# A change to a kernel

A Trainium2 kernel in raw Bass. Each change is traced through the code before it is run; then its result is given, and at the end why.

## The kernel

This version passes the check below. Parts that the changes do not touch are left out, as marked.

~~~python
from contextlib import ExitStack
import numpy as np
import concourse.bass as bass
import concourse.mybir as mybir
from concourse.alu_op_type import AluOpType as ALU
F32 = mybir.dt.float32
I32 = mybir.dt.int32
ACT = mybir.ActivationFunctionType
AX = mybir.AxisListType
P = 128
N_NODES = 3125
N_EDGES = 103125
MUL_S, MUL_V = 64, 32
D_VEC = 3 * MUL_V
D = MUL_S + D_VEC
TILES = -(-N_NODES // P)
NODES_PAD = TILES * P
# ... lines 18 to 24 stand in the diff
NB0, NB1 = 8, 10
REC = NB0 + NB1 + 4
SH = NB0 + NB1
NH0, NH1 = 64, 100
COPIES = 4
ACC_ROWS = NODES_PAD + P
EPS = 1e-5
BANK = 512
AVG = 0.25
def build(nc, t_in, out):
    ctx = ExitStack()
    with ctx:
        def sb(name, shape, dt=F32):
            return ctx.enter_context(nc.sbuf_tensor(name, shape, dt))
        def sem(name):
            return ctx.enter_context(nc.semaphore(name))
        psum = ctx.enter_context(nc.psum_tensor("psum", [P, 8, BANK], F32))
        X = sb("X", [P, TILES, D])
        skip = sb("skip", [P, TILES, D])
        sums = sb("sums", [P, COPIES, TILES, D])
        stage = sb("stage", [P, GROUP, D])
        xTs = sb("xTs", [MUL_S, GROUP, P])
        xTv = sb("xTv", [D_VEC, GROUP, P])
        table_rows = sb("table_rows", [P, GROUP, D])
        stat = sb("stat", [P, 6, TILES])
        ident = sb("ident", [P, P])
        before_mask = sb("before_mask", [P, P])
        dump_row = sb("dump_row", [P, 1])
        dump_row_i = sb("dump_row_i", [P, 1], I32)
        node_vec = sb("node_vec", [P, TILES])
        gains = sb("gains", [P, D - 2 * MUL_V])
        rec = sb("rec", [P, RING, PAIR, REC])
        key = sb("key", [P, RING, PAIR, 2], I32)
        target = sb("target", [P, RING, PAIR])
        gath = sb("gath", [P, RING, PAIR, D])
        recT = sb("recT", [PAIR * REC, 2, P])
        hidA = sb("hidA", [P, 2, PAIR * P])
        hidB = sb("hidB", [P, 2, P])
# ... lines 63 to 75 stand in the diff
        acc = [[nc.dram_tensor(f"acc{n}_{c}", [ACC_ROWS, D], F32, kind="Internal").ap() for c in range(COPIES)]
               for n in range(2)]
        loaded, zeroed = sem("loaded"), sem("zeroed")
        const, scaled = sem("const"), sem("scaled")
        with nc.Block() as block:
            @block.sync
            def _(sp):
                sp.dma_start(X[:, :, :], t_in["x"].rearrange("(t p) d -> p t d", p=P)).then_inc(loaded, 16)
                sp.dma_start(node_vec[:, :], t_in["node_vec"]).then_inc(loaded, 16)
                sp.dma_start(gains[:, :], t_in["gains"].unsqueeze(0).broadcast_to([P, MUL_S + MUL_V])).then_inc(loaded, 16)
                for k in WEIGHTS:
                    sp.dma_start(w[k][:, :], t_in[k]).then_inc(loaded, 16)
                sp.wait_ge(loaded, 16 * (3 + len(WEIGHTS)))
            @block.gpsimd
            def _(pool):
                pool.memset(ident[:, :], 0.0).then_inc(const, 1)
                pool.memset(before_mask[:, :], 1.0).then_inc(const, 1)
                pool.iota(dump_row_i[:, :], pattern=[[0, 1]], base=NODES_PAD, channel_multiplier=1).then_inc(const, 1)
                pool.wait_ge(const, 3)
                pool.affine_select(out=ident[:, :], in_=ident[:, :], compare_op=ALU.not_equal, fill=1.0, base=0,
                                   pattern=[[-1, P]], channel_multiplier=1).then_inc(const, 1)
                pool.affine_select(out=before_mask[:, :], in_=before_mask[:, :], compare_op=ALU.is_gt, fill=0.0,
                                   base=0, pattern=[[-1, P]], channel_multiplier=1).then_inc(const, 1)
            @block.vector
            def _(dve):
                dve.wait_ge(const, 5)
                dve.tensor_copy(dump_row[:, :], dump_row_i[:, :]).then_inc(const, 1)
                dve.memset(sums[:, 0, :, :], 0.0).then_inc(scaled, 1)
                dve.memset(sums[:, 1, 0, :], 0.0).then_inc(scaled, 1)
                dve.wait_ge(loaded, 16 * (3 + len(WEIGHTS)))
                for k, lo, hi, f in SCALES:
                    dve.tensor_scalar(w[k][lo:hi, :], w[k][lo:hi, :], f, None, ALU.mult).then_inc(scaled, 1)
            @block.scalar
            def _(act):
                act.wait_ge(scaled, 2)
                for n in range(2):
                    for c in range(COPIES):
                        act.dma_start(acc[n][c].rearrange("(p r) d -> p (r d)", p=P),
                                      sums[:, 0:2, :, :].rearrange("p c t d -> p (c t d)")[:, 0:ACC_ROWS // P * D],
                                      ).then_inc(zeroed, 16)
                act.wait_ge(zeroed, 16 * 2 * COPIES)
        for layer in range(2):
            node_projection(nc, layer, sem, psum, X, skip, stage, xTs, xTv, table_rows, ident, node_vec, w,
                            table[layer])
            edge_layer(nc, layer, sem, psum, t_in, rec, key, target, gath, recT, hidA, hidB, outer, sw, mid, midT,
                       same, junk, before, dump, dest, msg, msg_sum, before_mask, dump_row, ident, w,
                       table[layer], acc[layer])
            finish_layer(nc, layer, sem, X, skip, sums, stat, gains, node_vec, acc[layer], out)
def node_projection(nc, layer, sem, psum, X, skip, stage, xTs, xTv, table_rows, ident, node_vec, w, table):
    flat = psum[:, :, :].rearrange("p b c -> p (b c)")
    staged, turned, taken = sem(f"n{layer}_staged"), sem(f"n{layer}_turned"), sem(f"n{layer}_taken")
    projected, evacuated, stored = sem(f"n{layer}_projected"), sem(f"n{layer}_evacuated"), sem(f"n{layer}_stored")
    OUT = 3
# ... lines 129 to 132 left out
    with nc.Block() as block:
        @block.vector
        def _(dve):
            with dve.Fori(0, groups) as g:
                dve.wait_ge(turned, g)
                dve.tensor_copy(stage[:, :, :], X[:, bass.ds(g * GROUP, GROUP), :]).then_inc(staged, 1)
                dve.wait_ge(turned, g + 1)
                dve.tensor_copy(xTv[:, :, :].rearrange("k t n -> k (t n)"),
                                flat[0:D_VEC, 2 * BANK:2 * BANK + GROUP * P]).then_inc(taken, 1)
                dve.wait_ge(projected, g + 1)
                if layer == 0:
                    dve.wait_ge(evacuated, g * per_group + 2)
                dve.tensor_copy(skip[:, bass.ds(g * GROUP, GROUP), :], results[:, :, D:2 * D]).then_inc(evacuated, 1)
                if layer == 1:
                    a = node_vec[:, bass.ds(g * GROUP, GROUP)].unsqueeze(2).broadcast_to([P, GROUP, D])
                    dve.wait_ge(stored, 16 * g)
                    dve.tensor_tensor(table_rows[:, :, :], results[:, :, 0:D], a, ALU.mult).then_inc(evacuated, 2)
        @block.tensor
        def _(pe):
            with pe.Fori(0, groups) as g:
                pe.wait_ge(staged, g + 1)
                pe.wait_ge(evacuated, g * per_group)
                for k in range(GROUP):
                    pe.transpose(flat[0:D_VEC, 2 * BANK + k * P:2 * BANK + (k + 1) * P], stage[:, k, MUL_S:D], ident[:, :])
                    mm = pe.transpose(flat[0:MUL_S, k * P:(k + 1) * P], stage[:, k, 0:MUL_S], ident[:, :])
                mm.then_inc(turned, 1)
                pe.wait_ge(taken, 2 * g + 2)
                for k in range(GROUP):
                    for half in range(2):
                        ws = w[f"node_s{layer}"][:, half * MUL_S:(half + 1) * MUL_S]
                        wv = w[f"node_v{layer}"][:, half * D_VEC:(half + 1) * D_VEC]
                        pe.matmul(psum[:, OUT + k, half * D:half * D + MUL_S], xTs[:, k, :], ws, start=True, stop=True)
                        mm = pe.matmul(psum[:, OUT + k, half * D + MUL_S:(half + 1) * D], xTv[:, k, :], wv,
                                       start=True, stop=True)
                mm.then_inc(projected, 1)
        @block.scalar
        def _(act):
            with act.Fori(0, groups) as g:
                act.wait_ge(turned, g + 1)
                act.activation(xTs[:, :, :].rearrange("k t n -> k (t n)"), flat[0:MUL_S, 0:GROUP * P],
                               ACT.Copy).then_inc(taken, 1)
                if layer == 0:
                    act.wait_ge(projected, g + 1)
                    act.wait_ge(stored, 16 * g)
                    act.activation(table_rows[:, :, :], results[:, :, 0:D], ACT.Copy).then_inc(evacuated, 2)
        @block.sync
        def _(sp):
            with sp.Fori(0, groups) as g:
                sp.wait_ge(evacuated, g * per_group + per_group)
                sp.dma_start(table_v[:, bass.ds(g * GROUP, GROUP), :], table_rows[:, :, :]).then_inc(stored, 16)
            sp.wait_ge(stored, 16 * groups)
def edge_layer(nc, layer, sem, psum, t_in, rec, key, target, gath, recT, hidA, hidB, outer, sw, mid, midT,
               same, junk, before, dump, dest, msg, msg_sum, before_mask, dump_row, ident, w, table, acc):
    L0 = layer == 0
    gather_col, scatter_col = (1, 0) if L0 else (0, 1)
    hidden = NH0 if L0 else NH1
# ... lines 189 to 194 stand in the diff
    rows_v = t_in["rec"].rearrange("(s p j) f -> s p (j f)", p=P, j=PAIR)
    keys_v = t_in["keys"].rearrange("(s p j) f -> s p (j f)", p=P, j=PAIR)
    def name(what):
        return sem(f"e{layer}_{what}")
    edges_loaded = [name(f"edges_loaded{u}") for u in range(RING)]
    gathered = [name(f"gathered{u}") for u in range(RING)]
# ... lines 201 to 207 stand in the diff
    pool_turns = name("pool_turns")
    ps_turn = psum[:, 0, :]
    ps_hA = psum[:, 1, 0:PAIR * P]
    ps_hB = psum[:, 1, PAIR * P:PAIR * P + P]
    ps_w = [psum[:, 2 + b, 0:PAIR * n_w].rearrange("p (j n) -> p j n", j=PAIR) for b in range(2)]
    ps_mid = [psum[:, 4 + j, :].rearrange("p (k e) -> p k e", k=4) for j in range(PAIR)]
    ps_msg = psum[:, 6, 0:PAIR * D].rearrange("p (j d) -> p j d", j=PAIR)
    ps_sum = psum[:, 7, 0:PAIR * D].rearrange("p (j d) -> p j d", j=PAIR)
    def ahead(r, u, k):
        return r + (u + k) // RING, (u + k) % RING
    def exists(r, u):
# ... lines 219 to 224 stand in the diff
                turn(r, u)
# ... lines 226 to 233 stand in the diff
        return mid[:, b, :, 96:n_mid].rearrange("p j (c n) -> p j c n", c=3)
    with nc.Block() as block:
        @block.sync
        def _(sp):
# ... lines 238 to 244 stand in the diff
                             keys_v[bass.ds(s, 1), :, :].rearrange("s p f -> (s p) f")).then_inc(edges_loaded[u], 16)
            for u in range(RING):
                load(0, u)
            with sp.Fori(1, ROUNDS) as r:
                for u in range(RING):
                    load(r, u)
        @block.gpsimd
        def _(pool):
            def gather(r, u):
# ... lines 254 to 260 stand in the diff
                        gath[:, u, j, :], None, table,
                        bass.IndirectOffsetOnAxis(ap=key[:, u, j, gather_col:gather_col + 1], axis=0),
                    ).then_inc(gathered[u], 16)
            def scatter(r, u):
                s = RING * r + u
                pool.wait_ge(sum_ready, s + 1)
                pool.wait_ge(dest_ready, s + 1)
# ... lines 268 to 274 stand in the diff
                    pool.indirect_dma_start(
                        acc[c], bass.IndirectOffsetOnAxis(ap=dest[:, u, j:j + 1], axis=0),
                        msg_sum[:, u % 2, j, :], None, compute_op=ALU.add,
                    ).then_inc(scattered[c], 16)
# ... lines 279 to 286 stand in the diff
        @block.tensor
        def _(pe):
            def turn_edges(r, u):
                s = RING * r + u
                pe.wait_ge(edges_loaded[u], 32 * r + 32)
                if not_first(r, u, 1):
                    pe.wait_ge(same_ready, s)
                pe.wait_ge(target_ready, s + 1)
                for j in range(PAIR):
                    pe.transpose(ps_turn[:, P * (1 + j):P * (2 + j)], target[:, u, j:j + 1].broadcast_to([P, P]),
                                 ident[:, :])
                mm = pe.transpose(ps_turn[0:PAIR * REC, 0:P], rec[:, u, :, :].rearrange("p j f -> p (j f)"), ident[:, :])
                mm.then_inc(turned, 1)
            def hidden_a(r, u):
                s = RING * r + u
                if not_first(r, u, 1):
                    pe.wait_ge(actB_ready if L0 else actA_ready, s)
                pe.wait_ge(recT_ready, s + 1)
                if L0:
                    mm = pe.matmul(ps_hA[:, 0:P], mlp_in[:, :], recT[:, u % 2, :], start=True, stop=True)
                else:
                    for j in range(PAIR):
                        mm = pe.matmul(ps_hA[0:NH1, j * P:(j + 1) * P], mlp_in[:, j * NH1:(j + 1) * NH1],
                                       recT[:, u % 2, :], start=True, stop=True)
                mm.then_inc(hA_ready, 1)
            def hidden_b(r, u):
                s = RING * r + u
                pe.wait_ge(actA_ready, s + 1)
                pe.matmul(ps_hB, w["mlp_mid0"][:, :], hidA[:, u % 2, 0:P], start=True, stop=True).then_inc(hB_ready, 1)
# ... lines 316 to 322 stand in the diff
                                   start=True, stop=True)
                else:
                    for j in range(PAIR):
                        mm = pe.matmul(ps_w[u % 2][:, j, :], hidA[0:NH1, u % 2, j * P:(j + 1) * P], mlp_out[:, :],
                                       start=True, stop=True)
# ... lines 328 to 336 stand in the diff
                                          mid[:, u % 2, j, starts[k]:starts[k] + widths[k]], ident[:, :])
                    mm.then_inc(midT_psum, 1)
            def project(r, u):
                s = RING * r + u
                if not_first(r, u, 1):
# ... lines 342 to 351 stand in the diff
                if not_first(r, u, 1):
# ... lines 353 to 375 stand in the diff
            def targets(r, u):
                s = RING * r + u
                act.wait_ge(edges_loaded[u], 32 * r + 32)
                if not_first(r, u, RING):
                    act.wait_ge(dest_ready, s - RING + 1)
                act.activation(target[:, u, :], key[:, u, :, scatter_col], ACT.Copy).then_inc(target_ready, 1)
            def take_turned(r, u):
                s = RING * r + u
                act.wait_ge(turned, s + 1)
                if not_first(r, u, 2):
                    act.wait_ge(hA_ready, s - 1)
                act.activation(recT[:, u % 2, :], ps_turn[0:PAIR * REC, 0:P], ACT.Copy).then_inc(recT_ready, 1)
            def activate_a(r, u):
                s = RING * r + u
                act.wait_ge(hA_ready, s + 1)
                if not_first(r, u, 2):
                    act.wait_ge(hB_ready if L0 else w_ready, s - 1)
                if L0:
                    act.activation(hidA[:, u % 2, 0:P], ps_hA[:, 0:P], ACT.Silu, scale=NB0 ** -0.5).then_inc(actA_ready, 1)
                else:
                    act.activation(hidA[0:NH1, u % 2, :], ps_hA[0:NH1, :], ACT.Relu,
                                   scale=NB1 ** -0.5).then_inc(actA_ready, 1)
            def activate_b(r, u):
                s = RING * r + u
                act.wait_ge(hB_ready, s + 1)
                if not_first(r, u, 2):
                    act.wait_ge(w_ready, s - 1)
                act.activation(hidB[:, u % 2, :], ps_hB, ACT.Silu, scale=NH0 ** -0.5).then_inc(actB_ready, 1)
# ... lines 404 to 447 stand in the diff
            def same_targets(r, u):
                s = RING * r + u
                dve.wait_ge(recT_ready, s + 1)
                if not_first(r, u, RING):
                    dve.wait_ge(sum_psum, s - RING + 1)
# ... lines 453 to 560 stand in the diff
    total = sums[:, 0, :, :]
    spare = sums[:, 1, :, :]
    scal, vec = slice(0, MUL_S), slice(MUL_S, D)
    def over(n, k):
        return stat[:, n, :].unsqueeze(2).broadcast_to([P, TILES, k])
    with nc.Block() as block:
        @block.sync
        def _(sp):
            for c in range(COPIES):
                sp.dma_start(sums[:, c, :, :], acc[c][0:NODES_PAD, :].rearrange("(t p) d -> p t d", p=P)).then_inc(loaded, 16)
            sp.wait_ge(loaded, 16 * COPIES)
        n = [0]
        @block.vector
        def _(dve):
            def step(ins):
                ins.then_inc(done, 1)
                n[0] += 1
                dve.wait_ge(done, n[0])
            dve.wait_ge(loaded, 16 * COPIES)
            step(dve.tensor_tensor(sums[:, 0, :, :], sums[:, 0, :, :], sums[:, 1, :, :], ALU.add))
            step(dve.tensor_tensor(sums[:, 2, :, :], sums[:, 2, :, :], sums[:, 3, :, :], ALU.add))
            step(dve.tensor_tensor(total, total, sums[:, 2, :, :], ALU.add))
            step(dve.tensor_tensor(total, total, skip[:, :, :], ALU.add))
            if layer == 1:
                step(dve.tensor_tensor(total, total, node_vec[:, :].unsqueeze(2).broadcast_to([P, TILES, D]), ALU.mult))
            if layer == 0:
                step(dve.tensor_tensor(spare, total, total, ALU.mult))
                step(dve.tensor_reduce(stat[:, 0, :], spare[:, :, scal], AX.X, ALU.add))
                step(dve.tensor_reduce(stat[:, 1, :], spare[:, :, vec], AX.X, ALU.add))
                step(dve.tensor_scalar(stat[:, 0, :], stat[:, 0, :], 1.0 / MUL_S, EPS, ALU.mult, ALU.add))
                step(dve.tensor_scalar(stat[:, 1, :], stat[:, 1, :], 1.0 / MUL_V, EPS, ALU.mult, ALU.add))
                dve.wait_ge(roots, 1)
                step(dve.reciprocal(stat[:, 2:4, :], stat[:, 2:4, :]))
                step(dve.tensor_tensor(total[:, :, scal], total[:, :, scal], over(2, MUL_S), ALU.mult))
                step(dve.tensor_tensor(total[:, :, vec], total[:, :, vec], over(3, D_VEC), ALU.mult))
                step(dve.tensor_tensor(total[:, :, scal], total[:, :, scal],
                                       gains[:, 0:MUL_S].unsqueeze(1).broadcast_to([P, TILES, MUL_S]), ALU.mult))
                tv = total[:, :, vec].rearrange("p t (c n) -> p t c n", c=3)
                step(dve.tensor_tensor(tv, tv, gains[:, MUL_S:].unsqueeze(1).unsqueeze(1)
                                       .broadcast_to([P, TILES, 3, MUL_V]), ALU.mult))
            step(dve.tensor_tensor(X[:, :, scal], X[:, :, scal], total[:, :, scal], ALU.add))
            xv = X[:, :, vec].rearrange("p t (n c) -> p t n c", c=3)
            step(dve.tensor_tensor(xv, xv, total[:, :, vec].rearrange("p t (c n) -> p t n c", c=3), ALU.add))
            step(dve.tensor_reduce(stat[:, 0, :], X[:, :, :], AX.X, ALU.add))
            step(dve.tensor_scalar(stat[:, 0, :], stat[:, 0, :], 1.0 / D, None, ALU.mult))
            step(dve.tensor_tensor(X[:, :, :], X[:, :, :], over(0, D), ALU.subtract))
            step(dve.tensor_tensor(spare, X[:, :, :], X[:, :, :], ALU.mult))
            step(dve.tensor_reduce(stat[:, 1, :], spare, AX.X, ALU.add))
            step(dve.tensor_scalar(stat[:, 1, :], stat[:, 1, :], 1.0 / D, EPS, ALU.mult, ALU.add))
            dve.wait_ge(roots, 2 if layer == 0 else 1)
            step(dve.reciprocal(stat[:, 3, :], stat[:, 3, :]))
            step(dve.tensor_tensor(X[:, :, :], X[:, :, :], over(3, D), ALU.mult))
# ... lines 613 to 615 left out
        def _(act):
            if layer == 0:
                act.wait_ge(done, first_root)
                act.activation(stat[:, 2:4, :], stat[:, 0:2, :], ACT.Sqrt).then_inc(roots, 1)
            act.wait_ge(done, last - 2)
            act.activation(stat[:, 3, :], stat[:, 1, :], ACT.Sqrt).then_inc(roots, 1)
            if layer == 1:
                act.wait_ge(done, last)
                full = N_NODES // P
                act.dma_start(out[0:full * P, :].rearrange("(t p) d -> p t d", p=P), X[:, 0:full, :]).then_inc(stored, 16)
                act.dma_start(out[full * P:N_NODES, :], X[0:N_NODES - full * P, full, :]).then_inc(stored, 16)
# ... lines 627 to 631 left out
SCALES = [
    ("node_s0", 0, MUL_S, MUL_S ** -0.5), ("node_v0", 0, D_VEC, MUL_V ** -0.5),
    ("node_s1", 0, MUL_S, MUL_S ** -0.5), ("node_v1", 0, D_VEC, MUL_V ** -0.5),
# ... lines 635 to 638 left out
def kernel(x, src, dst, edge_attr_10, edge_attr_4, edge_attr_8, node_vec1, **p):
# ... lines 640 to 645 left out
    arrays["x"] = np.zeros((NODES_PAD, D), f)
# ... lines 647 to 651 left out
    sh = np.asarray(edge_attr_4)
    arrays["rec"] = np.zeros((EDGES_PAD, REC), f)
    arrays["rec"][:N_EDGES] = np.concatenate([np.asarray(edge_attr_8), np.asarray(edge_attr_10), sh[:, 1:4], sh[:, 0:1]], 1)
# ... lines 655 to 657 left out
    def per_component(m):
        b = np.zeros((MUL_V, 3, 3, MUL_V), f)
# ... lines 660 to 685 left out
    out = nc.dram_tensor("out", (N_NODES, D), F32, kind="ExternalOutput").ap()
# ... lines 687 to 689 left out
~~~

## The check

Each version is built for the chip and then run in the instruction-level simulator with its race detector on. The run must end, and the outputs must be finite and agree with the reference within bounds. A version can fail by a data race, a semaphore race, a deadlock, NaN or inf, wrong values, a read of memory that it has not written, or a refusal by the build. The simulator fills memory that was never written with NaN and refuses most reads of bytes that still belong to an earlier tile.

## Change 1, to the kernel above

~~~diff
--- before.py
+++ after.py
@@ -18,7 +18,7 @@
 GROUP = 5
 PAIR = 2
 STEP = PAIR * P
-RING = 4
+RING = 6
 ROUNDS = -(-N_EDGES // (STEP * RING))
 STEPS = ROUNDS * RING
 EDGES_PAD = STEPS * STEP
@@ -63,13 +63,13 @@
         outer = sb("outer", [P, PAIR, 3 * 192])
         sw = sb("sw", [P, PAIR, MUL_S])
         mid = sb("mid", [P, 2, PAIR, 480])
-        midT = sb("midT", [P, PAIR, 4, P])
+        midT = sb("midT", [P, 2, PAIR, 4, P])
         same = sb("same", [P, RING, PAIR, P])
         junk = sb("junk", [P, PAIR, P])
         before = sb("before", [P, RING, PAIR])
         dump = sb("dump", [P, RING, PAIR])
         dest = sb("dest", [P, RING, PAIR], I32)
-        msg = sb("msg", [P, PAIR, D])
+        msg = sb("msg", [P, 2, PAIR, D])
         msg_sum = sb("msg_sum", [P, 2, PAIR, D])
         w = {k: sb("w_" + k, list(t_in[k].shape)) for k in WEIGHTS}
         table = [nc.dram_tensor(f"table{n}", [NODES_PAD, D], F32, kind="Internal").ap() for n in range(2)]
@@ -189,6 +189,7 @@
     n_w = 224 if L0 else 192
     widths = [96, 128, 128, 128] if L0 else [96] * 4
     n_mid = sum(widths)
+    PARTS = 13 if L0 else 9
     starts = [sum(widths[:k]) for k in range(4)]
     out_s, out_v = w[f"out_s{layer}"], w[f"out_v{layer}"]
     mlp_in, mlp_out = w[f"mlp_in{layer}"], w[f"mlp_out{layer}"]
@@ -201,7 +202,7 @@
     scattered = [name(f"scattered{c}") for c in range(COPIES)]
     target_ready, turned, recT_ready = name("target_ready"), name("turned"), name("recT_ready")
     hA_ready, actA_ready, hB_ready, actB_ready = name("hA"), name("actA"), name("hB"), name("actB")
-    w_ready, mid_ready, midT_psum, midT_ready = name("w"), name("mid"), name("midT_psum"), name("midT")
+    w_ready, midT_psum, midT_ready = name("w"), name("midT_psum"), name("midT")
     msg_psum, msg_ready, sum_psum, sum_ready = name("msg_psum"), name("msg"), name("sum_psum"), name("sum")
     same_ready, before_ready, dump_ready, dest_ready = name("same"), name("before"), name("dump"), name("dest")
     part = name("part")
@@ -219,6 +220,8 @@
         return not isinstance(r, int) or 0 <= RING * r + u < STEPS
     def not_first(r, u, depth):
         return not isinstance(r, int) or RING * r + u >= depth
+    def uses(r, u):
+        return RING // 2 * r + u // 2
     def run(eng, turn):
         for r in (-1, 0):
             for u in range(RING):
@@ -226,8 +229,9 @@
         with eng.Fori(1, ROUNDS - 1) as r:
             for u in range(RING):
                 turn(r, u)
-        for u in range(RING):
-            turn(ROUNDS - 1, u)
+        for r in (ROUNDS - 1, ROUNDS):
+            for u in range(RING):
+                turn(r, u)
     def scalars(b):
         return mid[:, b, :, 0:96]
     def vectors(b):
@@ -238,7 +242,7 @@
             def load(r, u):
                 s = RING * r + u
                 if not_first(r, u, RING):
-                    sp.wait_ge(mid_ready, s - RING + 1)
+                    sp.wait_ge(part, PARTS * (s - RING + 1))
                 sp.dma_start(rec[:, u, :, :].rearrange("p j f -> p (j f)"),
                              rows_v[bass.ds(s, 1), :, :].rearrange("s p f -> (s p) f")).then_inc(edges_loaded[u], 16)
                 sp.dma_start(key[:, u, :, :].rearrange("p j f -> p (j f)"),
@@ -254,7 +258,7 @@
                 s = RING * r + u
                 pool.wait_ge(edges_loaded[u], 32 * r + 32)
                 if not_first(r, u, RING):
-                    pool.wait_ge(mid_ready, s - RING + 1)
+                    pool.wait_ge(part, PARTS * (s - RING + 1))
                 pool.sem_inc(pool_turns, 1)
                 for j in range(PAIR):
                     pool.indirect_dma_start(
@@ -268,7 +272,7 @@
                 for j in range(PAIR):
                     c = PAIR * (u % 2) + j
                     if not_first(r, u, 2):
-                        pool.wait_ge(scattered[c], 32 * r + 16 * (u // 2))
+                        pool.wait_ge(scattered[c], 16 * uses(r, u))
                 pool.sem_inc(pool_turns, 1)
                 for j in range(PAIR):
                     c = PAIR * (u % 2) + j
@@ -279,8 +283,8 @@
             def turn(r, u):
                 if exists(*ahead(r, u, 3)):
                     gather(*ahead(r, u, 3))
-                if exists(r, u):
-                    scatter(r, u)
+                if exists(*ahead(r, u, -2)):
+                    scatter(*ahead(r, u, -2))
             run(pool, turn)
             for c in range(COPIES):
                 pool.wait_ge(scattered[c], 16 * STEPS // 2)
@@ -316,7 +320,7 @@
             def edge_weights(r, u):
                 s = RING * r + u
                 if not_first(r, u, 2):
-                    pe.wait_ge(mid_ready, s - 1)
+                    pe.wait_ge(part, PARTS * (s - 1))
                 pe.wait_ge(actB_ready if L0 else actA_ready, s + 1)
                 if L0:
                     mm = pe.matmul(ps_w[u % 2].rearrange("p j n -> p (j n)"), hidB[:, u % 2, :], mlp_out[:, :],
@@ -328,9 +332,9 @@
                 mm.then_inc(w_ready, 1)
             def turn_messages(r, u):
                 s = RING * r + u
-                pe.wait_ge(mid_ready, s + 1)
                 if not_first(r, u, 1):
                     pe.wait_ge(midT_ready, 2 * s)
+                pe.wait_ge(part, PARTS * (s + 1))
                 for j in range(PAIR):
                     for k in range(4):
                         mm = pe.transpose(ps_mid[j][0:widths[k], k, :],
@@ -342,10 +346,10 @@
                     pe.wait_ge(msg_ready, s)
                 for j in range(PAIR):
                     pe.wait_ge(midT_ready, 2 * s + j + 1)
-                    pe.matmul(ps_msg[:, j, 0:MUL_S], midT[0:96, j, 0, :], out_s[:, :], start=True, stop=True)
+                    pe.matmul(ps_msg[:, j, 0:MUL_S], midT[0:96, u % 2, j, 0, :], out_s[:, :], start=True, stop=True)
                     for c in range(3):
                         mm = pe.matmul(ps_msg[:, j, MUL_S + c * MUL_V:MUL_S + (c + 1) * MUL_V],
-                                       midT[0:widths[1], j, 1 + c, :], out_v[:, :], start=True, stop=True)
+                                       midT[0:widths[1], u % 2, j, 1 + c, :], out_v[:, :], start=True, stop=True)
                 mm.then_inc(msg_psum, 1)
             def sum_same(r, u):
                 s = RING * r + u
@@ -353,23 +357,23 @@
                     pe.wait_ge(sum_ready, s)
                 pe.wait_ge(msg_ready, s + 1)
                 for j in range(PAIR):
-                    mm = pe.matmul(ps_sum[:, j, :], same[:, u, j, :], msg[:, j, :], start=True, stop=True)
+                    mm = pe.matmul(ps_sum[:, j, :], same[:, u, j, :], msg[:, u % 2, j, :], start=True, stop=True)
                 mm.then_inc(sum_psum, 1)
             def turn(r, u):
-                if exists(*ahead(r, u, 3)):
-                    turn_edges(*ahead(r, u, 3))
                 if exists(*ahead(r, u, 2)):
                     hidden_a(*ahead(r, u, 2))
-                if exists(r, u):
-                    turn_messages(r, u)
+                if exists(*ahead(r, u, -1)):
+                    project(*ahead(r, u, -1))
                 if L0 and exists(*ahead(r, u, 2)):
                     hidden_b(*ahead(r, u, 2))
                 if exists(r, u):
-                    project(r, u)
+                    turn_messages(r, u)
                 if exists(*ahead(r, u, 2)):
                     edge_weights(*ahead(r, u, 2))
-                if exists(r, u):
-                    sum_same(r, u)
+                if exists(*ahead(r, u, 3)):
+                    turn_edges(*ahead(r, u, 3))
+                if exists(*ahead(r, u, -2)):
+                    sum_same(*ahead(r, u, -2))
             run(pe, turn)
         @block.scalar
         def _(act):
@@ -404,44 +408,43 @@
             def take_mid(r, u, j):
                 s = RING * r + u
                 act.wait_ge(midT_psum, 2 * s + j + 1)
-                if not_first(r, u, 1):
-                    act.wait_ge(msg_psum, s)
+                if not_first(r, u, 2):
+                    act.wait_ge(msg_psum, s - 1)
                 if L0:
-                    act.activation(midT[0:96, j, 0, :], ps_mid[j][0:96, 0, :], ACT.Copy)
-                    act.activation(midT[:, j, 1:4, :], ps_mid[j][:, 1:4, :], ACT.Copy).then_inc(midT_ready, 1)
+                    act.activation(midT[0:96, u % 2, j, 0, :], ps_mid[j][0:96, 0, :], ACT.Copy)
+                    act.activation(midT[:, u % 2, j, 1:4, :], ps_mid[j][:, 1:4, :], ACT.Copy).then_inc(midT_ready, 1)
                 else:
-                    act.activation(midT[0:96, j, :, :], ps_mid[j][0:96, :, :], ACT.Copy).then_inc(midT_ready, 1)
+                    act.activation(midT[0:96, u % 2, j, :, :], ps_mid[j][0:96, :, :], ACT.Copy).then_inc(midT_ready, 1)
             def take_msg(r, u):
                 s = RING * r + u
                 act.wait_ge(msg_psum, s + 1)
-                if not_first(r, u, 1):
-                    act.wait_ge(sum_psum, s)
-                act.activation(msg[:, :, :], ps_msg, ACT.Copy).then_inc(msg_ready, 1)
+                if not_first(r, u, 2):
+                    act.wait_ge(sum_psum, s - 1)
+                act.activation(msg[:, u % 2, :, :], ps_msg, ACT.Copy).then_inc(msg_ready, 1)
             def take_sum(r, u):
                 s = RING * r + u
                 for j in range(PAIR):
                     c = PAIR * (u % 2) + j
                     if not_first(r, u, 2):
-                        act.wait_ge(scattered[c], 32 * r + 16 * (u // 2))
+                        act.wait_ge(scattered[c], 16 * uses(r, u))
                 act.wait_ge(sum_psum, s + 1)
                 act.activation(msg_sum[:, u % 2, :, :], ps_sum, ACT.Copy).then_inc(sum_ready, 1)
             def turn(r, u):
+                if exists(*ahead(r, u, 4)):
+                    targets(*ahead(r, u, 4))
                 if exists(*ahead(r, u, 2)):
                     activate_a(*ahead(r, u, 2))
-                if exists(r, u):
-                    take_mid(r, u, 0)
+                if exists(*ahead(r, u, -1)):
+                    take_msg(*ahead(r, u, -1))
+                if L0 and exists(*ahead(r, u, 2)):
+                    activate_b(*ahead(r, u, 2))
+                for j in range(PAIR):
+                    if exists(r, u):
+                        take_mid(r, u, j)
                 if exists(*ahead(r, u, 3)):
                     take_turned(*ahead(r, u, 3))
-                if exists(r, u):
-                    take_mid(r, u, 1)
-                if L0 and exists(*ahead(r, u, 2)):
-                    activate_b(*ahead(r, u, 2))
-                if exists(r, u):
-                    take_msg(r, u)
-                if exists(*ahead(r, u, 4)):
-                    targets(*ahead(r, u, 4))
-                if exists(r, u):
-                    take_sum(r, u)
+                if exists(*ahead(r, u, -2)):
+                    take_sum(*ahead(r, u, -2))
             run(act, turn)
         @block.vector
         def _(dve):
@@ -453,108 +456,124 @@
                 dve.tensor_tensor(same[:, u, :, :], ps_turn[:, P:3 * P].rearrange("p (j e) -> p j e", j=PAIR),
                                   target[:, u, :].unsqueeze(2).broadcast_to([P, PAIR, P]),
                                   ALU.is_equal).then_inc(same_ready, 1)
+            def count_before(r, u):
+                s = RING * r + u
                 dve.wait_ge(same_ready, s + 1)
+                if not_first(r, u, 1):
+                    dve.wait_ge(before_ready, 2 * s)
                 for j in range(PAIR):
                     dve.scalar_tensor_tensor(junk[:, j, :], same[:, u, j, :], 1.0, before_mask[:, :], ALU.mult, ALU.mult,
                                              accum_out=before[:, u, j:j + 1]).then_inc(before_ready, 1)
-            def destinations(r, u):
-                s = RING * r + u
-                for j in range(PAIR):
-                    if not_first(r, u, RING):
-                        dve.wait_ge(scattered[PAIR * (u % 2) + j], 32 * r + 16 * (u // 2) - 16)
+            def dump_rows(r, u):
+                s = RING * r + u
                 dve.wait_ge(before_ready, 2 * s + 2)
                 dve.tensor_scalar(dump[:, u, :], before[:, u, :], 1.0, dump_row[:, 0:1], ALU.min,
                                   ALU.mult).then_inc(dump_ready, 1)
+            def destinations(r, u):
+                s = RING * r + u
+                for j in range(PAIR):
+                    if not_first(r, u, RING):
+                        dve.wait_ge(scattered[PAIR * (u % 2) + j], 16 * (uses(r, u) - RING // 2 + 1))
                 dve.wait_ge(dump_ready, s + 1)
                 dve.tensor_tensor(dest[:, u, :], dump[:, u, :], target[:, u, :], ALU.max).then_inc(dest_ready, 1)
-            def products_0(r, u):
-                s = RING * r + u
+            def views(r, u):
                 b = u % 2
-                done = 13 * s
+                scal, vec = gath[:, u, :, 0:MUL_S], gath[:, u, :, MUL_S:D].rearrange("p j (a n) -> p j a n", a=3)
+                return scal, vec, rec[:, u, :, SH:SH + 4], ps_w[b], scalars(b), vectors(b)
+            def weighted_scalars(r, u):
+                s = RING * r + u
+                scal, _, sh, wt, mid_s, _ = views(r, u)
+                if not_first(r, u, 2):
+                    dve.wait_ge(midT_psum, 2 * s - 2)
+                dve.wait_ge(w_ready, s + 1)
+                dve.tensor_tensor(sw[:, :, :], wt[:, :, 64:128], scal, ALU.mult).then_inc(part, 1)
+                for j in range(PAIR):
+                    dve.scalar_tensor_tensor(mid_s[:, j, 0:MUL_S], wt[:, j, 0:64], sh[:, j, 3:4], scal[:, j, :],
+                                             ALU.mult, ALU.mult).then_inc(part, 1)
+            def spread_scalars(r, u):
+                _, _, sh, _, _, mid_v = views(r, u)
+                dve.tensor_tensor(mid_v[:, :, :, 0:64], sw[:, :, :].unsqueeze(2).broadcast_to([P, PAIR, 3, 64]),
+                                  sh[:, :, 0:3].unsqueeze(3).broadcast_to([P, PAIR, 3, 64]),
+                                  ALU.mult).then_inc(part, 1)
+            def turn_0(a, b):
                 slots = outer[:, :, 0:480].rearrange("p j (a b n) -> p j a b n", a=3, b=5)
                 flat = outer[:, :, 0:480].rearrange("p j (q n) -> p j q n", n=MUL_V)
                 trace = outer[:, :, :].rearrange("p j (a m) -> p j a m", a=3)[:, :, :, 0:MUL_V]
-                scal, vec = gath[:, u, :, 0:MUL_S], gath[:, u, :, MUL_S:D].rearrange("p j (a n) -> p j a n", a=3)
-                sh = rec[:, u, :, SH:SH + 4]
-                dve.wait_ge(edges_loaded[u], 32 * r + 32)
-                dve.wait_ge(gathered[u], 32 * r + 32)
-                if not_first(r, u, 1):
-                    dve.wait_ge(mid_ready, s)
-                for j in range(PAIR):
-                    dve.tensor_tensor(slots[:, j, :, 0:4, :],
-                                      vec[:, j, :, :].unsqueeze(2).broadcast_to([P, 3, 4, MUL_V]),
-                                      sh[:, j, :].unsqueeze(1).unsqueeze(3).broadcast_to([P, 3, 4, MUL_V]),
+                if b:
+                    same_targets(*b)
+                if a:
+                    r, u = a
+                    s = RING * r + u
+                    done = PARTS * s
+                    _, vec, sh, wt, mid_s, mid_v = views(r, u)
+                    dve.wait_ge(edges_loaded[u], 32 * r + 32)
+                    dve.wait_ge(gathered[u], 32 * r + 32)
+                    if not_first(r, u, 1):
+                        dve.wait_ge(part, done)
+                    for j in range(PAIR):
+                        dve.tensor_tensor(slots[:, j, :, 0:4, :],
+                                          vec[:, j, :, :].unsqueeze(2).broadcast_to([P, 3, 4, MUL_V]),
+                                          sh[:, j, :].unsqueeze(1).unsqueeze(3).broadcast_to([P, 3, 4, MUL_V]),
+                                          ALU.mult).then_inc(part, 1)
+                if b:
+                    count_before(*b)
+                if a:
+                    dve.wait_ge(part, done + 2)
+                    for c in range(3):
+                        a1, a2 = (c + 1) % 3, (c + 2) % 3
+                        dve.tensor_tensor(flat[:, :, 5 * c + 4, :], flat[:, :, 5 * a1 + a2, :],
+                                          flat[:, :, 5 * a2 + a1, :], ALU.subtract).then_inc(part, 1)
+                    weighted_scalars(r, u)
+                    dve.wait_ge(part, done + 5)
+                    dve.tensor_reduce(flat[:, :, 1, :], trace.rearrange("p j a n -> p j n a"), AX.X,
+                                      ALU.add).then_inc(part, 1)
+                    for j in range(PAIR):
+                        dve.tensor_tensor(mid_v[:, j, :, 64:128], slots[:, j, :, 3:5, :].rearrange("p a b n -> p a (b n)"),
+                                          wt[:, j, 128:192].unsqueeze(1).broadcast_to([P, 3, 64]),
+                                          ALU.mult).then_inc(part, 1)
+                if b:
+                    dump_rows(*b)
+                if a:
+                    dve.wait_ge(part, done + 9)
+                    dve.tensor_tensor(mid_s[:, :, MUL_S:96], wt[:, :, 192:224], flat[:, :, 1, :],
                                       ALU.mult).then_inc(part, 1)
-                dve.wait_ge(part, done + 2)
-                for c in range(3):
-                    a1, a2 = (c + 1) % 3, (c + 2) % 3
-                    dve.tensor_tensor(flat[:, :, 5 * c + 4, :], flat[:, :, 5 * a1 + a2, :], flat[:, :, 5 * a2 + a1, :],
-                                      ALU.subtract).then_inc(part, 1)
-                dve.wait_ge(part, done + 5)
-                dve.tensor_reduce(flat[:, :, 1, :], trace.rearrange("p j a n -> p j n a"), AX.X,
-                                  ALU.add).then_inc(part, 1)
-                if not_first(r, u, 2):
-                    dve.wait_ge(midT_psum, 2 * s - 2)
-                dve.wait_ge(w_ready, s + 1)
-                wt = ps_w[b]
-                dve.tensor_tensor(sw[:, :, :], wt[:, :, 64:128], scal, ALU.mult).then_inc(part, 1)
-                for j in range(PAIR):
-                    dve.scalar_tensor_tensor(scalars(b)[:, j, 0:MUL_S], wt[:, j, 0:64], sh[:, j, 3:4], scal[:, j, :],
-                                             ALU.mult, ALU.mult).then_inc(part, 1)
-                for j in range(PAIR):
-                    dve.tensor_tensor(vectors(b)[:, j, :, 64:128], slots[:, j, :, 3:5, :].rearrange("p a b n -> p a (b n)"),
-                                      wt[:, j, 128:192].unsqueeze(1).broadcast_to([P, 3, 64]),
-                                      ALU.mult).then_inc(part, 1)
-                dve.wait_ge(part, done + 11)
-                dve.tensor_tensor(scalars(b)[:, :, MUL_S:96], wt[:, :, 192:224], flat[:, :, 1, :],
-                                  ALU.mult).then_inc(part, 1)
-                dve.tensor_tensor(vectors(b)[:, :, :, 0:64], sw[:, :, :].unsqueeze(2).broadcast_to([P, PAIR, 3, 64]),
-                                  sh[:, :, 0:3].unsqueeze(3).broadcast_to([P, PAIR, 3, 64]),
-                                  ALU.mult).then_inc(part, 1)
-                dve.wait_ge(part, done + 13)
-                dve.sem_inc(mid_ready, 1)
-            def products_1(r, u):
-                s = RING * r + u
-                b = u % 2
-                done = 10 * s
+                    spread_scalars(r, u)
+                    destinations(r, u)
+            def turn_1(a, b):
                 ve = outer[:, :, 0:D_VEC].rearrange("p j (a n) -> p j a n", a=3)
                 dot = outer[:, :, D_VEC:D_VEC + MUL_V]
-                scal, vec = gath[:, u, :, 0:MUL_S], gath[:, u, :, MUL_S:D].rearrange("p j (a n) -> p j a n", a=3)
-                sh = rec[:, u, :, SH:SH + 4]
-                dve.wait_ge(edges_loaded[u], 32 * r + 32)
-                dve.wait_ge(gathered[u], 32 * r + 32)
-                if not_first(r, u, 1):
-                    dve.wait_ge(mid_ready, s)
-                dve.tensor_tensor(ve, vec, sh[:, :, 0:3].unsqueeze(3).broadcast_to([P, PAIR, 3, MUL_V]),
-                                  ALU.mult).then_inc(part, 1)
-                dve.wait_ge(part, done + 1)
-                dve.tensor_reduce(dot, ve.rearrange("p j a n -> p j n a"), AX.X, ALU.add).then_inc(part, 1)
-                if not_first(r, u, 2):
-                    dve.wait_ge(midT_psum, 2 * s - 2)
-                dve.wait_ge(w_ready, s + 1)
-                wt = ps_w[b]
-                dve.tensor_tensor(sw[:, :, :], wt[:, :, 64:128], scal, ALU.mult).then_inc(part, 1)
-                for j in range(PAIR):
-                    dve.scalar_tensor_tensor(scalars(b)[:, j, 0:MUL_S], wt[:, j, 0:64], sh[:, j, 3:4], scal[:, j, :],
-                                             ALU.mult, ALU.mult).then_inc(part, 1)
-                for j in range(PAIR):
-                    dve.scalar_tensor_tensor(vectors(b)[:, j, :, 64:96], vec[:, j, :, :], sh[:, j, 3:4],
-                                             wt[:, j, 128:160].unsqueeze(1).broadcast_to([P, 3, MUL_V]),
-                                             ALU.mult, ALU.mult).then_inc(part, 1)
-                dve.wait_ge(part, done + 7)
-                dve.tensor_tensor(scalars(b)[:, :, MUL_S:96], wt[:, :, 160:192], dot, ALU.mult).then_inc(part, 1)
-                dve.tensor_tensor(vectors(b)[:, :, :, 0:64], sw[:, :, :].unsqueeze(2).broadcast_to([P, PAIR, 3, 64]),
-                                  sh[:, :, 0:3].unsqueeze(3).broadcast_to([P, PAIR, 3, 64]),
-                                  ALU.mult).then_inc(part, 2)
-                dve.wait_ge(part, done + 10)
-                dve.sem_inc(mid_ready, 1)
-            products = products_0 if L0 else products_1
+                if b:
+                    same_targets(*b)
+                if a:
+                    r, u = a
+                    s = RING * r + u
+                    done = PARTS * s
+                    _, vec, sh, wt, mid_s, mid_v = views(r, u)
+                    dve.wait_ge(edges_loaded[u], 32 * r + 32)
+                    dve.wait_ge(gathered[u], 32 * r + 32)
+                    if not_first(r, u, 1):
+                        dve.wait_ge(part, done)
+                    dve.tensor_tensor(ve, vec, sh[:, :, 0:3].unsqueeze(3).broadcast_to([P, PAIR, 3, MUL_V]),
+                                      ALU.mult).then_inc(part, 1)
+                if b:
+                    count_before(*b)
+                if a:
+                    weighted_scalars(r, u)
+                    dve.tensor_reduce(dot, ve.rearrange("p j a n -> p j n a"), AX.X, ALU.add).then_inc(part, 1)
+                    for j in range(PAIR):
+                        dve.scalar_tensor_tensor(mid_v[:, j, :, 64:96], vec[:, j, :, :], sh[:, j, 3:4],
+                                                 wt[:, j, 128:160].unsqueeze(1).broadcast_to([P, 3, MUL_V]),
+                                                 ALU.mult, ALU.mult).then_inc(part, 1)
+                if b:
+                    dump_rows(*b)
+                if a:
+                    dve.wait_ge(part, done + 5)
+                    dve.tensor_tensor(mid_s[:, :, MUL_S:96], wt[:, :, 160:192], dot, ALU.mult).then_inc(part, 1)
+                    spread_scalars(r, u)
+                    destinations(r, u)
             def turn(r, u):
-                if exists(*ahead(r, u, 3)):
-                    same_targets(*ahead(r, u, 3))
-                if exists(*ahead(r, u, 1)):
-                    destinations(*ahead(r, u, 1))
-                    products(*ahead(r, u, 1))
+                a, b = ahead(r, u, 1), ahead(r, u, 3)
+                (turn_0 if L0 else turn_1)(a if exists(*a) else None, b if exists(*b) else None)
             run(dve, turn)
 def finish_layer(nc, layer, sem, X, skip, sums, stat, gains, node_vec, acc, out):
     loaded, done, roots, stored = (sem(f"f{layer}_{k}") for k in ("loaded", "done", "roots", "stored"))
~~~

### Trace

**Step 1. Hunks in order.**
- RING goes 4 to 6. Ring slots of rec, key, target, gath, same, before, dump, dest grow, and ROUNDS, STEPS, EDGES_PAD change.
- midT and msg gain a dimension of 2.
- PARTS (13 or 9) is added and semaphore `mid_ready` is removed.
- `uses` is added, and `run` gains round ROUNDS.
- Load, gather and edge_weights wait on `part` instead of `mid_ready`. Scatter waits use `uses`, and scatter moves to `ahead -2`.
- PE: project moves to -1, sum_same to -2, turn_edges to the end. midT and msg are indexed by `u % 2`. Banks 0 to 7 keep their assignment.
- ACT: take_mid and take_msg wait two steps back, and the turn is reordered.
- DVE: same_targets is split into same_targets, count_before and dump_rows. The products become turn_0 and turn_1 with rearranged `part` waits.

**Step 2. Space and trip counts.** Per partition: X, skip and sums take 96,000 bytes, and projection buffers 11,520. The ring buffers take about 15 KB, midT 8,192, mid 7,680, and the rest stays small. The total is near 163 KB, far from the roughly 208 KiB limit. ROUNDS = ceil(103125/1536) = 68 and STEPS = 408. The host padding lines are partly left out, but they name EDGES_PAD.

**Step 3. Do the round boundaries hold?** `ahead(r, 0, -2)` gives (r-1, 4). At r = ROUNDS, u = 0 this is step 406 and u = 1 is step 407; later ones fail `exists`. At r = 1 in the loop, step 4 arrives as a symbolic round 0. `not_first` returns True and scatter waits for 16*uses = 3*0+2 = 2 uses, 32. Steps 0 and 2 supply exactly that. Every -1 or -2 call there has depth at most 2, so treating it as not first is valid.

**Step 4. Scattered counts.** For even step 6: uses = 3, and take_sum and scatter wait 48, which is steps 0, 2, 4. `destinations` waits 16*(3-3+1) = 16, which is step 0, the former owner of dest slot 0. For step 407, uses = 203 and 203 earlier odd steps exist. The final 16*204 is reached.

**Step 5. Deadlock?** In turn t PE runs hidden_a(t+2), which needs recT from ACT turn t-1. Then project(t-1) needs midT and msg(t-2), both from ACT by turn t-1 or the take_msg of that turn. hidden_b(t+2) needs activate_a(t+2), early in ACT turn t. turn_messages(t) needs DVE's step t, made in DVE turn t-1. That needs w_ready from PE turn t-2 and recT(t+2) from ACT turn t-1. The latter needs turn_edges(t+2), last but one in PE turn t-1, and that needs same(t+1) from DVE turn t-2. The chain goes backwards everywhere. targets(t+4) needs dest(t-2), from DVE turn t-3. Pool gather(t+3) needs part through step t-3. No cycle appears.

**Step 6. PSUM.** Bank 0: turn_edges waits `same_ready, s`, and same_targets itself waited for recT_ready, so both readers have ended. Bank 1: hidden_a waits actB_ready (layer 0) or actA_ready (layer 1); hidden_b waits actA_ready. Banks 2 and 3: edge_weights waits `PARTS * (s - 1)`, all of step s-2. Banks 4 and 5: `midT_ready, 2 * s`. Bank 6: `msg_ready, s`. Bank 7: `sum_ready, s`. Each bank is handed over by a wait.

**Step 7. Double buffers.** take_mid(s) overwrites the half used by s-2 and waits `msg_psum, s - 1`, which is project(s-2). take_msg(s) waits `sum_psum, s - 1`, which is sum_same(s-2). Both match. same_targets(s) waits sum_psum s-5, the reader of slot s-6.

**Step 8. turn_0 counts.** slots bring `part` to done+2, then comes `wait_ge(part, done + 2)`. Cross terms reach +5 and weighted_scalars +8. The trace reduce is behind `done + 5`, reaching +9, and mid_v reaches +11. `wait_ge(part, done + 9)` precedes mid_s (+12), which reads flat 1, and spread (+13), which reads sw written at +6. The mid_v reads of slots 3 and 4 sit behind `done + 5`. PARTS = 13 agrees. Every read of a DVE result has a wait.

**Step 9. The split helper functions.** count_before waits `same_ready, s + 1`, dump_rows waits `before_ready, 2 * s + 2`, and destinations waits `dump_ready, s + 1`. junk's rewrite has `before_ready, 2 * s`. These are closed.

**Step 10. turn_1 counts.** ve reaches +1, weighted_scalars +4, the dot reduce +5, the two mid_v writes +7, mid_s +8, spread +9. PARTS = 9 agrees. mid_s reads dot after `wait_ge(part, done + 5)`, and sw (+2) is covered by the same wait.
Which wait covers the reduce's read of ve? The removed code had `dve.wait_ge(part, done + 1)` between them. In the new code the waits after the write of ve are:
- count_before: `same_ready, s_b + 1`, from same_targets, issued before ve.
- count_before: `before_ready, 2 * s_b`, from the previous turn.
- weighted_scalars: `midT_psum, 2 * s - 2`, PE work on step s-2.
- weighted_scalars: `w_ready, s + 1`, from PE edge_weights, which depends on MLP data and on `part` for step s-2.

None of them follows from completion of ve. At layer 1, step 0, `part` could still be 0 when `tensor_reduce(dot, ve...)` is issued. The same holds at step 200 and at step 407, where b is None and only three instructions intervene.

**Step 11. Do the intervening instructions close it?** The Trainium skill's VectorE page says that DRAIN does not make a same-engine read-after-write safe. It measured stale reads with consecutive operations, and one intervening operation removed the effect. So silicon values are probably right here. That measurement is no semaphore order, though, and the page adds that the compiler treats such a dependence as needing a semaphore. For the race detector, the write of `outer[:, :, 0:96]` and the read of it have no edge. In-order completion helps only when a later instruction's increment is awaited, and none after ve is awaited before the reduce.

**Step 12. Remaining places.** Rewriting ve in the next step follows `wait_ge(part, done)`, after the old reduce. rec and gath reuse waits for all parts of step s-6, whose last part reads rec. `part` is incremented by DVE alone, and its peak is 13*408 = 5304.

**Step 13. Weighing.** Layer 0, the ring arithmetic and the pipeline shift hold. The one uncovered access is layer 1's reduce over ve, present on every step. The expected first failure is a data race on `outer` between two VectorE instructions. The remaining doubt is whether the detector accepts the intervening instructions as separation.

Verdict before the run: it fails with a data race (chance of passing: 22 in 100).

### Result

The version failed with a data race.

~~~text
RaceCondition: Single-core race (core 0)
READ(outer) without proper synchronization with prior op WRITE(outer) which is DVE instruction #7427, but this READ is only synchronized with DVE instructions through #7426.
Prior Instruction I-5035 : DVE TensorTensor wait:S[e1_gathered0]>=32 out=[dt.float32@outer_set:[[1152, 128], [576, 2], [1, 96]]] in=[dt.float32@gath_set+64:[[1920, 128], [160, 2], [1, 96]], dt.float32@rec_set+18:[[264, 128], [22, 2], [1, 3], [0, 32]]] op=AluOpType.mult  update:S[e1_part]++1
Current Instruction I-5044 : DVE TensorReduce out=[dt.float32@outer_set+96:[[1152, 128], [576, 2], [1, 32]]] in=[dt.float32@outer_set:[[1152, 128], [576, 2], [1, 32], [32, 3]]] op=AluOpType.add axis=AxisListType.X  update:S[e1_part]++1
~~~

## Trying a fix

Step 10 found it: I-5035 writes `ve` in `outer` as DVE instruction #7427, waiting `e1_gathered0` at 32, and I-5044 reduces it while synchronized only through #7426. The repair must supply the completion of `ve` before the `dot` reduce; here, a wait for count `done + 1` just ahead of it.

~~~diff
--- before.py
+++ after.py
@@ -560,4 +560,5 @@
                 if a:
                     weighted_scalars(r, u)
+                    dve.wait_ge(part, done + 1)
                     dve.tensor_reduce(dot, ve.rearrange("p j a n -> p j n a"), AX.X, ALU.add).then_inc(part, 1)
                     for j in range(PAIR):
~~~

The write of `ve` brings `part` to `done + 1`, so the new wait orders it before the reduce. The increments of `weighted_scalars` may already stand beyond that count, but `turn_0` uses the same form with `done + 5`. No increment is added, so PARTS stays 9, and the awaited one is issued earlier, so no deadlock arises. The other layer 1 dependences have waits; a hidden fault later in layer 1 is the remaining risk. Chance of passing: 92 in 100.

The patched version passed the check.

The run confirms that the one wait removes the reported race and that layer 1 then ends with values within bounds; the patched version was not run on a chip. The patch cures the fault by ordering the `dot` reduce after the write of `ve`. It gives up only the freedom of that reduce, and of what follows it on VectorE, to issue before the write has finished. The reordering and PARTS stay.

## Why change 1 failed

The rule comes from the message: a read needs a wait or an explicit drain that covers the earlier write, even on one engine. Before the change, `dve.wait_ge(part, done + 1)` stood ahead of the `tensor_reduce` into `dot`. The change moved the reduce behind `count_before` and `weighted_scalars` and dropped that wait. DVE alone increments `part`, in its queue order, so reaching `done + 1` means that the write is complete; the later increments of `weighted_scalars` are ordered after the counted one.

On a chip, five compute instructions stand between write and read here, and three at the end. The Trainium skill's VectorE page measured that one intervening DVE op removes the stale read, so likely only the checker objects (not run). That is a measurement, not an order: the page adds that AWS's compiler treats a same-engine read-after-write as needing a semaphore.

The trace in hindsight. The trace's forecast was right, and step 10 decided it: it asked which wait covers the reduce's read of `ve` and found none. The recounts hold: 408 steps, 9 and 13 parts, waits of 32, 48 and 16 on `scattered`, 3264 at the end, and a `part` peak of 5304. Two details of step 1 are false: `dump_rows` was split out of `destinations`, not out of `same_targets`, which gave up only `count_before`. Step 1 also puts `turn_edges` at the end of the PE turn, where it stands last but one, before `sum_same`. The verdict rests on neither. Step 13's doubt, whether the intervening instructions satisfy the detector, is settled: they do not. The pass of the patched version supports the ring, PSUM and deadlock steps in the simulator only. Step 2 rested partly on weight shapes and padding lines that are left out.

To carry over. When VectorE instructions are reordered to fill a wait and the wait is deleted, look for another wait whose count covers the producer before its first reader. Intervening instructions on the same engine did not satisfy the race detector here.
